# A change to a kernel

A Trainium2 kernel in raw Bass. Each change is traced through the code before it is run; then its result is given, and at the end why.

## The inputs

From the reference program:

~~~python
kernel_name = 'mk_prb_d1_jaxref_r4_e89807'
_drawn_inputs = setup_inputs
def setup_inputs(seed: int=0):
    np.random.seed(seed)
    _w = jnp.asarray
    def _L0_attn_setup():
        import jax, jax.numpy as jnp
        import numpy as np
        B, T, D, H, R = (1, 1024, 256, 16, 64)
        HD = D // H
        STD = 0.02
        def _low_rank_proj(x, a, b):
            mid = jnp.einsum('btd,hdr->bhtr', x, a)
            return jnp.einsum('bhtr,hrd->bhtd', mid, b)
        key = jax.random.key(seed)
        ks = jax.random.split(key, 8)
        return {'hidden_states': jax.random.normal(ks[0], (B, T, D), jnp.float32), 'q_a': STD * jax.random.normal(ks[1], (H, D, R), jnp.float32), 'q_b': STD * jax.random.normal(ks[2], (H, R, HD), jnp.float32), 'k_a': STD * jax.random.normal(ks[3], (H, D, R), jnp.float32), 'k_b': STD * jax.random.normal(ks[4], (H, R, HD), jnp.float32), 'v_w': STD * jax.random.normal(ks[5], (D, D), jnp.float32), 'v_b': jnp.zeros((D,), jnp.float32), 'o_w': STD * jax.random.normal(ks[6], (D, D), jnp.float32), 'o_b': jnp.zeros((D,), jnp.float32)}
    _L0_attn_in = _L0_attn_setup()
    def _L0_ffn_setup():
        import jax, jax.numpy as jnp
        import numpy as np
        N_EXPERT_CAPACITY = 2
        key = jax.random.key(seed)
        k1, k2, k3, k4 = jax.random.split(key, 4)
        B, S, D, E, F = (8, 256, 256, 8, 512)
        x = jax.random.normal(k1, (B, S, D), dtype=jnp.float32)
        choice_w = jax.random.uniform(k2, (E, D), dtype=jnp.float32, minval=-1.0, maxval=1.0) * (1.0 / np.sqrt(D))
        w1 = jax.random.uniform(k3, (E, D, F), dtype=jnp.float32, minval=-1.0, maxval=1.0) * (1.0 / np.sqrt(D))
        w2 = jax.random.uniform(k4, (E, F, D), dtype=jnp.float32, minval=-1.0, maxval=1.0) * (1.0 / np.sqrt(F))
        return {'x': x, 'choice_w': choice_w, 'w1': w1, 'w2': w2}
    _L0_ffn_in = _L0_ffn_setup()
    _d = {'L0_attn_hidden_states': _L0_attn_in['hidden_states'], 'L0_attn_q_a': _L0_attn_in['q_a'], 'L0_attn_q_b': _L0_attn_in['q_b'], 'L0_attn_k_a': _L0_attn_in['k_a'], 'L0_attn_k_b': _L0_attn_in['k_b'], 'L0_attn_v_w': _L0_attn_in['v_w'], 'L0_attn_v_b': _L0_attn_in['v_b'], 'L0_attn_o_w': _L0_attn_in['o_w'], 'L0_attn_o_b': _L0_attn_in['o_b'], 'L0_ffn_choice_w': _L0_ffn_in['choice_w'], 'L0_ffn_w1': _L0_ffn_in['w1'], 'L0_ffn_w2': _L0_ffn_in['w2']}
    _x0 = _d['L0_attn_hidden_states']
    _d['L0_attn_hidden_states'] = jax.random.normal(jax.random.fold_in(jax.random.key(seed), 1), (16, 512, 256), dtype=_x0.dtype)
    del _x0
    return _d
def setup_inputs(seed=0):
    import zlib
    import numpy as np
    out = dict(_drawn_inputs(seed))
    spreads = {'L0_attn_v_b': (0.0, 0.292), 'L0_attn_o_b': (0.0, 0.1)}
    factors = {'L0_attn_q_a': 8.0,
     'L0_attn_q_b': 8.0,
     'L0_attn_k_a': 8.0,
     'L0_attn_k_b': 8.0,
     'L0_attn_v_w': 4.8}
    for name, (base, spread) in spreads.items():
        noise = np.random.default_rng([zlib.crc32(name.encode()), seed]).standard_normal(out[name].shape)
        drawn = base * np.exp(spread * noise) if base else spread * noise
        out[name] = jnp.asarray(drawn.astype(out[name].dtype))
    for name, factor in factors.items():
        out[name] = (out[name] * factor).astype(out[name].dtype)
    return out
~~~

## The kernel

This version passes the check below. Parts that the changes do not touch are left out, as marked.

~~~python
import concourse.bass as bass
from concourse import mybir
from contextlib import ExitStack
B, T, D = 16, 512, 256
H, HD, R = 16, 16, 64
E, F = 8, 512
CAP = T * 2 // E
P = 128
TT, DT, FT = T // P, D // P, F // P
EPS = 1e-5
GH = 4
GB = H // GH
NG = B * GB
UN = 10
TERMS = ((0, 0), (0, 1), (1, 0), (0, 2), (2, 0), (1, 1))
KS = HD * len(TERMS)
SHIFT = 2
NEG = -1e30
GB4 = 4
EG = B // GB4
SCALE = 1.0 / HD ** 0.5
def unit_parts(t, transposed):
    pair, r = divmod(t, 5)
    a, b = 2 * pair, 2 * pair + 1
    parts = [[(a, 3)], [(a, 2), (a, 0)], [(a, 1), (b, 1)], [(b, 3)], [(b, 2), (b, 0)]][r]
    out, col = [], 0
    for h, i in parts:
        out.append((h, 3 - i if transposed else i, col, P * (i + 1)))
        col += P * (i + 1)
    return out
def slot_steps(b, g):
    G = GB * b + g
    put = {t: [] for t in range(UN)}
    if G + 2 < NG:
        put[3].append(("maxt", G + 2, 0))
    for t, j in zip((2, 3, 4, 5), range(TT)):
        put[t].append(("pv", G, j))
    if g == 0:
        if b + 2 < B:
            put[0].append(("xload", b + 2, 0))
            put[9].append(("lnstat", b + 2, 0))
        if b >= 1:
            put[1].append(("yt", b - 1, 0))
            put[4].append(("yt", b - 1, 1))
        if b + 1 < B:
            for t, tt in zip((5, 7, 9), range(TT)):
                put[t].append(("v", b + 1, tt))
    elif g == 1:
        if b >= 1:
            put[0].append(("o", b - 1, 0))
            put[5].append(("o", b - 1, 1))
        if b + 2 < B:
            put[7].append(("lnstat", b + 2, 1))
    elif g == 2:
        put[1].append(("xres", b, 0))
        if b + 1 < B:
            put[0].append(("v", b + 1, 3))
        if b + 2 < B:
            put[0].append(("lnapply", b + 2, 0))
            put[5].append(("xt", b + 2, 0))
            put[6].append(("xt", b + 2, 1))
            put[8].append(("qk", b + 2, 0))
    elif g == 3:
        if b + 2 < B:
            put[0].append(("mid", b + 2, 0))
            for t, mt in zip((1, 5, 7), (1, 2, 3)):
                put[t].append(("qk", b + 2, mt))
                put[t + 2].append(("mid", b + 2, mt))
    put[8].append(("ytr", G, 0))
    out = []
    for t in range(UN):
        out += [("scoret", G + 1, t)] * (G + 1 < NG) + [("score", G + 3, t)] * (G + 3 < NG) + put[t]
    return out
def prologue_steps():
    out = [("xload", 0, 0), ("lnstat", 0, 0), ("lnstat", 0, 1), ("lnapply", 0, 0), ("xload", 1, 0)]
# ... lines 76 to 78 left out
    out += [("wv", dt, 0) for dt in range(DT)]
    for b in range(2):
        if b == 1:
            out += [("lnstat", 1, 0), ("lnstat", 1, 1), ("lnapply", 1, 0)]
        out += [("xt", b, dt) for dt in range(DT)]
        for mt in range(4):
            out += [("qk", b, mt), ("mid", b, mt)]
        if b == 0:
            out += [("v", 0, tt) for tt in range(TT)]
            out += [("wo", dt, 0) for dt in range(DT)]
            out += [("score", 0, t) for t in range(UN)]
    out += [("score", 1, t) for t in range(UN)] + [("maxt", 0, 0)]
    out += [("score", 2, t) for t in range(UN)] + [("maxt", 1, 0)]
    return out + [("scoret", 0, t) for t in range(UN)]
def epilogue_steps():
    return [("yt", B - 1, 0), ("yt", B - 1, 1), ("o", B - 1, 0), ("o", B - 1, 1)]
def pair_steps(i):
    return [s for b in (2 * i, 2 * i + 1) for g in range(GB) for s in slot_steps(b, g)]
def build(nc, x, q_a, q_b, k_a, k_b, v_w, v_b, o_w, o_b, choice_w, w1, w2, out):
    fp32, f32r, bf16 = mybir.dt.float32, mybir.dt.float32r, mybir.dt.bfloat16
    i32, u32 = mybir.dt.int32, mybir.dt.uint32
    ALU, ACT, AX = mybir.AluOpType, mybir.ActivationFunctionType, mybir.AxisListType
    PAIRS = B // 2
    every = prologue_steps() + [s for i in range(PAIRS) for s in pair_steps(i)] + epilogue_steps()
    shared = [s for s in every if s[0] in ("foldt", "fold", "wv", "wo", "xt", "qk", "v", "maxt", "ytr", "yt", "o")]
    unit_of = {s: n for n, s in enumerate(shared)}
    split_of = {s: n for n, s in enumerate(s for s in shared if s[0] in ("fold", "wv", "wo", "xt", "qk", "yt"))}
    U_PAIR, S_PAIR = 44, 16
    for i in range(1, PAIRS - 2):
        for s, z in zip(pair_steps(i), pair_steps(i + 1)):
            assert s not in unit_of or unit_of[z] - unit_of[s] == U_PAIR
            assert s not in split_of or split_of[z] - split_of[s] == S_PAIR
    x_v = x.rearrange("b (t p) d -> b p t d", p=P)
    out_v = out.rearrange("b (t p) d -> b p t d", p=P)
    out_rows = out.rearrange("b t d -> (b t) d")
    xn_dram = nc.dram_tensor("xn_rows", (B * T, D), fp32, kind="Internal").ap()
    xn_v = xn_dram.rearrange("(b t p) d -> b p t d", b=B, p=P)
    ctx = ExitStack()
    with ctx:
        def sem(name):
            return ctx.enter_context(nc.semaphore(name))
        def keep(name, shape, dt):
            return ctx.enter_context(nc.sbuf_tensor(name, shape, dt))
# ... lines 122 to 124 left out
        banks = [ctx.enter_context(nc.psum_tensor(f"bank{i}", [P, 512], fp32)) for i in range(8)]
        with ExitStack() as mem:
            def sb(name, shape, dt):
                return mem.enter_context(nc.sbuf_tensor(name, shape, dt))
# ... lines 129 to 134 left out
            xres = sb("xres", [P, TT, D], fp32)
            xt_hi = sb("xt_hi", [P, DT, T], f32r)
            xt_lo = sb("xt_lo", [P, DT, T], f32r)
# ... lines 138 to 141 left out
            yt_hi = sb("yt_hi", [P, DT, T], f32r)
            yt_lo = sb("yt_lo", [P, DT, T], f32r)
# ... lines 144 to 154 left out
            wqk_hi = sb("wqk_hi", [P, DT, 2 * D], f32r)
            wqk_lo = sb("wqk_lo", [P, DT, 2 * D], f32r)
            wv_hi = sb("wv_hi", [P, DT, D + E], f32r)
            wv_lo = sb("wv_lo", [P, DT, D + E], f32r)
            wo_hi = sb("wo_hi", [P, DT, D], f32r)
            wo_lo = sb("wo_lo", [P, DT, D], f32r)
# ... lines 161 to 190 left out
            score_done = sem("score_done")
# ... lines 192 to 197 left out
            yraw_done = sem("yraw_done")
            rden_done = sem("rden_done")
            xres_in = sem("xres_in")
            xres_done = sem("xres_done")
            out_stored = sem("out_stored")
            SCORE, SCORET, Y, SHARED = banks[0:3], banks[3:5], banks[5], banks[6:8]
            SCORE_BANK = [0, 1, 2, 0, 1, 2, 0, 1, 2, 1]
            SCORE_BACK = [next(d for d in range(1, UN + 1) if SCORE_BANK[k - d] == SCORE_BANK[k]) for k in range(UN)]
            N_CONST = 10
            N_WEIGHTS = 16 * 13
            def program(eng, steps_fn):
                same = lambda value, per_pair: value
                steps_fn(prologue_steps() + pair_steps(0), same)
                with eng.Fori(1, PAIRS - 1) as i:
                    steps_fn(pair_steps(1), lambda value, per_pair: i * per_pair + (value - per_pair))
                steps_fn(pair_steps(PAIRS - 1) + epilogue_steps(), same)
            def bank_of(step):
                return unit_of[step] % 2
            def filled(step, at):
                return at(unit_of[step] // 2 + 1, U_PAIR // 2)
            def emptied(step, at):
                return at(unit_of[step] // 2 + 1, U_PAIR // 2)
            def split(step, at):
                return at(split_of[step] + 1, S_PAIR)
            block = mem.enter_context(nc.Block())
            @block.sync
            def _(sp):
                def steps(todo, at):
                    for step in todo:
                        kind, n, k = step
                        if kind == "xload":
                            if n >= 1:
                                sp.wait_ge(xn_done, at(n, 2))
                                sp.sem_inc(sp_past, 1)
                            sp.dma_start(xln[:], x_v[at(n, 2)]).then_inc(x_in, 16)
                        elif kind == "lnapply":
                            sp.wait_ge(xn_done, at(n + 1, 2))
                            sp.sem_inc(sp_past, 1)
                            sp.dma_start(xn_v[at(n, 2)], xn[:]).then_inc(xn_stored, 16)
                        elif kind == "mid":
                            if n >= 2 and k == 0:
                                sp.wait_ge(scoret_ready, at(UN * GB * (n - 1), 8 * UN))
                                sp.sem_inc(sp_past, 1)
                            sp.wait_ge(lo_done, at(GB * n + k + 1, 2 * GB))
                            side, half = divmod(k, 2)
                            stk = (qstk, kstk)[side][n % 2]
                            for t, term in enumerate(TERMS):
                                sp.dma_start(stk[HD * t:HD * t + HD, 8 * half:8 * half + 8, :],
                                             qk_part[term[side]][:, k, :]).then_inc(stacked[n % 2], 16)
                        elif kind == "xres":
                            if n >= 1:
                                sp.wait_ge(out_stored, at(16 * n, 32))
                                sp.sem_inc(sp_past, 1)
                            sp.dma_start(xres[:], x_v[at(n, 2)]).then_inc(xres_in, 16)
                        elif kind == "o" and k == 1:
                            sp.wait_ge(shared_done[bank_of(step)], emptied(step, at))
                            sp.sem_inc(sp_past, 1)
                            sp.wait_ge(shared_done[bank_of(("o", n, 0))], emptied(("o", n, 0), at))
                            sp.sem_inc(sp_past, 1)
                            sp.dma_start(out_v[at(n, 2)], xres[:]).then_inc(out_stored, 16)
                program(sp, steps)
                sp.wait_ge(xn_stored, 16 * B)
                sp.wait_ge(out_stored, 16 * B)
            @block.gpsimd
            def _(pool):
# ... lines 263 to 282 left out
                def steps(todo, at):
                    for step in todo:
                        kind, n, k = step
                        if kind == "lnstat" and k == 1:
                            pool.wait_ge(mv_done, at(n + 1, 2))
                            if n >= 1:
                                pool.wait_ge(xn_done, at(n, 2))
                            nc.gpsimd.tensor_tensor(vareps[:], meanvar[:, :, 1], eps[:], ALU.add).then_inc(vareps_done, 1)
                            pool.wait_ge(vareps_done, at(n + 1, 2))
                            nc.gpsimd.tensor_tensor(rstd[:], vareps[:], mhalf[:], ALU.pow).then_inc(rstd_done, 1)
                        elif kind == "mid":
                            pool.wait_ge(mid_done, at(GB * n + k + 1, 2 * GB))
                            if n >= 1:
                                pool.wait_ge(stacked[(n - 1) % 2], at(384 * ((n - 1) // 2 + 1), 384))
                            nc.gpsimd.tensor_tensor(qk_part[2][:, k, :], rest[k % 2][:], qk_part[1][:, k, :],
                                                    ALU.subtract).then_inc(lo_done, 1)
                        elif kind == "xres":
                            pool.wait_ge(xres_in, at(16 * (n + 1), 32))
                            if n == 0:
                                pool.wait_ge(weights_in, N_WEIGHTS)
                            nc.gpsimd.tensor_tensor(xres[:], xres[:], ob_all[:].unsqueeze(1).to_broadcast([P, TT, D]),
                                                    ALU.add).then_inc(xres_done, 1)
# ... lines 305 to 382 left out
            def _(dve):
                nc.vector.memset(foldb, 0.0).then_inc(foldb_zero, 1)
                def take_low(step, at, low, whole, high):
                    p = bank_of(step)
                    dve.wait_ge(hi_done, split(step, at))
                    nc.vector.tensor_tensor(low, whole, high, ALU.subtract).then_inc(shared_done[p], 1)
                def steps(todo, at):
                    for step in todo:
# ... lines 391 to 432 left out
                        elif kind == "v":
                            dve.wait_ge(logit_done, at(4 * n + k + 1, 8))
                            nc.vector.tensor_tensor(vaug[n % 2][:, k, :, 0:HD],
                                                    src[:, 0:D].rearrange("p (h j) -> p h j", h=H),
                                                    vb_all[:].rearrange("p (h j) -> p h j", h=H), ALU.add)\
                                .then_inc(shared_done[p], 1)
                        elif kind == "score":
                            u = UN * n + k
                            dve.wait_ge(score_ready, at(u + 1, 8 * UN))
                            if u >= 2:
                                dve.wait_ge(score_done, at(u - 1, 8 * UN))
                            if k == 0 and n >= 2:
                                dve.wait_ge(negmax_done, at(n - 1, 8))
                            dve.sem_inc(dve_past, 1)
                            for h, i, col, width in unit_parts(k, False):
                                last = nc.vector.tensor_tensor_reduce(
                                    out=junk[k % 2][:, col:col + width], in0=SCORE[SCORE_BANK[k]][:, col:col + width],
                                    in1=rowmask[:, T - width:T], scale=1.0, scalar=-3e38, op0=ALU.add, op1=ALU.max,
                                    accum_out=rowmax[n % 2][:, i, h:h + 1])
                            last.then_inc(score_done, 1)
                            if k == UN - 1:
                                if n >= 2:
                                    prev = ("maxt", n - 2, 0)
                                    dve.wait_ge(shared_ready[bank_of(prev)], filled(prev, at))
                                dve.wait_ge(score_done, at(u + 1, 8 * UN))
                                nc.vector.tensor_scalar(negmax[n % 2][:, :, 0, :], rowmax[n % 2][:], -1.0, None, ALU.mult)\
                                    .then_inc(neghi_done, 1)
# ... lines 460 to 463 left out
                        elif kind == "ytr":
                            dve.wait_ge(shared_ready[p], filled(step, at))
                            y4 = src[:].rearrange("p (q h c) -> p q h c", q=TT, h=GH)
                            if n >= 1:
                                prev = ("ytr", n - 1, 0)
                                dve.wait_ge(shared_done[bank_of(prev)], emptied(prev, at))
                            nc.vector.reciprocal(rden[:], y4[:, :, :, HD]).then_inc(rden_done, 1)
                            dve.wait_ge(rden_done, at(n + 1, 8))
                            if n % GB == 0 and n >= GB:
                                prev = ("yt", n // GB - 1, 1)
                                dve.wait_ge(shared_ready[bank_of(prev)], filled(prev, at))
                            g = n % GB
                            nc.vector.tensor_tensor(
                                ytok[:, :, GH * HD * g:GH * HD * (g + 1)].rearrange("p q (h c) -> p q h c", h=GH),
                                y4[:, :, :, 0:HD], rden[:].unsqueeze(3).to_broadcast([P, TT, GH, HD]), ALU.mult)\
                                .then_inc(shared_done[p], 1)
                        elif kind == "o":
                            dve.wait_ge(shared_ready[p], filled(step, at))
                            dve.wait_ge(xres_done, at(n + 1, 2))
                            nc.vector.tensor_tensor(xres[:, 2 * k:2 * k + 2, :],
                                                    src[:].rearrange("p (t d) -> p t d", t=2),
                                                    xres[:, 2 * k:2 * k + 2, :], ALU.add).then_inc(shared_done[p], 1)
                dve.wait_ge(consts, N_CONST)
                program(dve, steps)
            @block.tensor
            def _(pe):
                pe.wait_ge(consts, N_CONST)
                pe.wait_ge(weights_in, N_WEIGHTS)
                def three_passes(dst, left_hi, left_lo, right_hi, right_lo):
                    todo = [(left(dt), right(dt)) for dt in range(DT)
                            for left, right in ((left_hi, right_hi), (left_hi, right_lo), (left_lo, right_hi))]
                    for m, (a, b) in enumerate(todo):
                        last = nc.tensor.matmul(dst, a, b, start=m == 0, stop=m == len(todo) - 1)
                    return last
                def await_units(step, sources, at):
                    other = [s for s in sources if bank_of(s) != bank_of(step)] if step in unit_of else sources
                    for u in range(2):
                        mine = [s for s in other if bank_of(s) == u]
                        if mine:
                            pe.wait_ge(shared_done[u], emptied(max(mine, key=unit_of.get), at))
                def steps(todo, at):
                    for step in todo:
                        kind, n, k = step
                        if step in unit_of:
                            p, dst = bank_of(step), SHARED[bank_of(step)]
                            if unit_of[step] >= 2:
                                pe.wait_ge(shared_done[p], at(unit_of[step] // 2, U_PAIR // 2))
                        if kind == "foldt":
                            w, dt = divmod(n, DT)
                            for c in range(4):
                                h = 2 * (4 * k + c)
                                last = nc.tensor.transpose(dst[:, P * c:P * c + P],
                                                           fold_raw[w][:, dt, h:h + 2, :].rearrange("p h r -> p (h r)"), ident[:])
                            last.then_inc(shared_ready[p], 1)
                        elif kind == "fold":
                            await_units(step, [("foldt", n, half) for half in range(2)], at)
                            for c in range(H // 2):
                                last = nc.tensor.matmul(dst[:, 2 * HD * c:2 * HD * c + 2 * HD],
                                                        fold_t[c // 4][:, P * (c % 4):P * (c % 4) + P],
                                                        foldb[:, n // DT, c, :], start=True, stop=True)
                            last.then_inc(shared_ready[p], 1)
                        elif kind == "wv":
                            for t in range(DT):
                                nc.tensor.transpose(dst[:, P * t:P * t + P], vw_raw[:, t, P * n:P * n + P], ident[:])
                            nc.tensor.transpose(dst[:, D:D + E], choice_raw[:, P * n:P * n + P], ident[0:E, 0:E])\
                                .then_inc(shared_ready[p], 1)
                        elif kind == "wo":
                            for t in range(DT):
                                last = nc.tensor.transpose(dst[:, P * t:P * t + P], ow_raw[:, t, P * n:P * n + P], ident[:])
                            last.then_inc(shared_ready[p], 1)
                        elif kind == "xt":
                            pe.wait_ge(xn_done, at(n + 1, 2))
                            for tt in range(TT):
                                last = nc.tensor.transpose(dst[:, P * tt:P * tt + P], xn[:, tt, P * k:P * k + P], ident[:])
                            last.then_inc(shared_ready[p], 1)
                        elif kind == "qk":
                            await_units(step, [("xt", n, dt) for dt in range(DT)]
                                        + [("fold", w, 0) for w in range(2 * DT) if n == 0], at)
                            cols = slice(P * k, P * k + P)
                            three_passes(dst[:], lambda dt: wqk_hi[:, dt, cols], lambda dt: wqk_lo[:, dt, cols],
                                         lambda dt: xt_hi[:, dt, :], lambda dt: xt_lo[:, dt, :]).then_inc(shared_ready[p], 1)
                        elif kind == "v":
                            await_units(step, [("wv", dt, 0) for dt in range(DT) if n == 0], at)
                            rows = slice(P * k, P * k + P)
                            three_passes(dst[:, 0:D + E], lambda dt: xt_hi[:, dt, rows], lambda dt: xt_lo[:, dt, rows],
                                         lambda dt: wv_hi[:, dt, :], lambda dt: wv_lo[:, dt, :]).then_inc(shared_ready[p], 1)
                        elif kind == "score":
                            u, (b, g) = UN * n + k, divmod(n, GB)
                            if u >= SCORE_BACK[k]:
                                pe.wait_ge(score_done, at(u - SCORE_BACK[k] + 1, 8 * UN))
                            if g == 0 and k == 0:
                                pe.wait_ge(stacked[b % 2], at(384 * (b // 2 + 1), 384))
                            for h, i, col, width in unit_parts(k, False):
                                last = nc.tensor.matmul(SCORE[SCORE_BANK[k]][:, col:col + width],
                                                        qstk[b % 2][0:KS, GH * g + h, P * i:P * i + P],
                                                        kstk[b % 2][0:KS, GH * g + h, 0:width], start=True, stop=True)
                            last.then_inc(score_ready, 1)
                        elif kind == "maxt":
                            pe.wait_ge(negmax_done, at(n + 1, 8))
                            for i in range(TT):
                                last = nc.tensor.transpose(dst[:].bitcast(bf16)[0:2 * GH, P * i:P * i + P],
                                                           negmax[n % 2][:, i, :, :].rearrange("p s h -> p (s h)"), ident_bf[:])
                            last.then_inc(shared_ready[p], 1)
                        elif kind == "scoret":
                            u, (b, g) = UN * n + k, divmod(n, GB)
                            if u >= 2:
                                pe.wait_ge(exp_done, at(u - 1, 8 * UN))
                            if k == 0:
                                pe.wait_ge(max_in[n % 2], at(32 * (n // 2 + 1), 128))
                            for h, j, col, width in unit_parts(k, True):
                                nc.tensor.matmul(SCORET[k % 2][:, col:col + width],
# ... lines 575 to 597 left out
                        elif kind == "ytr":
                            pe.wait_ge(yraw_done, at(n + 1, 8))
                            for i in range(TT):
                                last = nc.tensor.transpose(dst[:, P * i:P * i + P], yraw[n % 2][:, P * i:P * i + P], ident[:])
                            last.then_inc(shared_ready[p], 1)
                        elif kind == "yt":
                            await_units(step, [("ytr", GB * n + g, 0) for g in range(GB)], at)
                            for tt in range(TT):
                                last = nc.tensor.transpose(dst[:, P * tt:P * tt + P], ytok[:, tt, P * k:P * k + P], ident[:])
                            last.then_inc(shared_ready[p], 1)
                        elif kind == "o":
                            await_units(step, [("yt", n, dt) for dt in range(DT)]
                                        + [("wo", dt, 0) for dt in range(DT) if n == 0], at)
                            for t in range(2):
                                rows = slice(P * (2 * k + t), P * (2 * k + t) + P)
                                last = three_passes(dst[:, D * t:D * t + D], lambda dt: yt_hi[:, dt, rows],
                                                    lambda dt: yt_lo[:, dt, rows], lambda dt: wo_hi[:, dt, :],
                                                    lambda dt: wo_lo[:, dt, :])
                            last.then_inc(shared_ready[p], 1)
                program(pe, steps)
        experts(nc, sem, ident, logits, banks, xn_dram, out_rows, w1, w2)
def expert_steps(e):
    out = []
    for grp in range(EG):
        n = EG * e + grp
        out += [("h", n, ft) for ft in range(FT)]
        if grp == EG - 1 and e + 1 < E:
            out.append(("w1", e + 1, 0))
        if n + 1 < E * EG:
            out += [("pick", n + 1, dt) for dt in range(DT)]
        if n + 3 < E * EG:
            out.append(("gather", n + 3, 0))
        out += [("down", n, j) for j in range(GB4 // 2)]
        if grp == EG - 1 and e + 1 < E:
            out.append(("w2", e + 1, 0))
    return out
def experts(nc, sem, ident, logits, banks, xn_dram, out_rows, w1, w2):
    fp32, f32r = mybir.dt.float32, mybir.dt.float32r
    i32, u32 = mybir.dt.int32, mybir.dt.uint32
    ALU, ACT, AX = mybir.AluOpType, mybir.ActivationFunctionType, mybir.AxisListType
    BE = B * E
# ... lines 639 to 643 left out
    with ExitStack() as mem:
        def sb(name, shape, dt):
            return mem.enter_context(nc.sbuf_tensor(name, shape, dt))
# ... lines 647 to 654 left out
        rows = sb("rows", [P, B, E], u32)
# ... lines 656 to 667 left out
        PICK, UP, DOWN = banks[0:2], banks[2:6], banks[6:8]
# ... lines 669 to 683 left out
        def program(eng, steps_fn):
            same = lambda value, per_expert: value
            steps_fn(start_steps + expert_steps(0), same)
            with eng.Fori(1, E - 1) as e:
                steps_fn(expert_steps(1), lambda value, per_expert: e * per_expert + (value - per_expert))
            steps_fn(expert_steps(E - 1), same)
# ... lines 690 to 692 left out
            def steps(todo, at):
                for kind, n, k in todo:
                    if kind == "w1":
                        if n >= 1:
                            sp.wait_ge(w1_done, at(n, 1))
                            sp.sem_inc(sp_past, 1)
                        sp.dma_start(w1_raw[:], w1_v[at(n, 1)]).then_inc(w1_in, 16)
                    elif kind == "w2":
                        if n >= 1:
                            sp.wait_ge(w2_done, at(n, 1))
                            sp.sem_inc(sp_past, 1)
                        sp.dma_start(w2_raw[:], w2_v[at(n, 1)]).then_inc(w2_in, 16)
            def ahead(todo, at):
                steps([(kind, n, k) for kind, n, k in todo if kind in ("w1", "w2")], at)
# ... lines 707 to 710 left out
            def steps(todo, at):
                for kind, n, k in todo:
                    grp = n % EG
                    if kind == "gather":
                        pool.wait_ge(sel_done, at(n + 1, EG))
                        if n >= 2:
                            pool.wait_ge(pick_ready, at(DT * (n - 1), EG * DT))
                        pool.sem_inc(pool_past, 1)
                        for j in range(GB4):
                            nc.gpsimd.indirect_dma_start(
                                out=picked[n % 2][:, j, :], out_offset=None, in_=xn_dram,
                                in_offset=bass.IndirectOffsetOnAxis(ap=row_sel[grp][:, j, :], axis=0)).then_inc(gathered[grp], 16)
                    elif kind == "down" and k == GB4 // 2 - 1:
                        pool.wait_ge(mixed_done, at((GB4 // 2) * (n + 1), EG * GB4 // 2))
                        if n >= EG:
                            pool.wait_ge(added[grp], at(16 * GB4 * (n // EG), 16 * GB4))
                        pool.sem_inc(pool_past, 1)
                        for j in range(GB4):
                            nc.gpsimd.indirect_dma_start(
                                out=out_rows, out_offset=bass.IndirectOffsetOnAxis(ap=row_sel[grp][:, j, :], axis=0),
                                in_=mixed[n % 2][:, j, :], in_offset=None, compute_op=ALU.add).then_inc(added[grp], 16)
# ... lines 732 to 740 left out
            def steps(todo, at):
                for kind, n, k in todo:
                    if kind == "w1":
                        act.wait_ge(w1_in, at(16 * (n + 1), 16))
                        if n >= 1:
                            act.wait_ge(up_ready, at(FT * EG * n, FT * EG))
                        nc.scalar.activation(w1_hi[:], w1_raw[:], ACT.Copy).then_inc(w1_high, 1)
                    elif kind == "w2":
                        act.wait_ge(w2_in, at(16 * (n + 1), 16))
                        if n >= 1:
                            act.wait_ge(down_ready, at(GB4 // 2 * EG * n, GB4 // 2 * EG))
                        nc.scalar.activation(w2_hi[:], w2_raw[:], ACT.Copy).then_inc(w2_high, 1)
                    elif kind == "pick":
                        act.wait_ge(pick_ready, at(DT * n + k + 1, DT * EG))
                        nc.scalar.activation(pt_hi[:, k, :], PICK[k][:], ACT.Copy).then_inc(pick_hi, 1)
                    elif kind == "h":
                        act.wait_ge(up_ready, at(FT * n + k + 1, FT * EG))
                        if FT * n + k >= 2:
                            act.wait_ge(hid_done, at(FT * n + k - 1, FT * EG))
                        nc.scalar.activation(hid[k % 2][:], UP[k][:], ACT.Silu).then_inc(silu_done, 1)
# ... lines 761 to 764 left out
            def then(ins):
                count[0] += 1
                ins.then_inc(gate_step, 1)
                dve.wait_ge(gate_step, count[0])
# ... lines 769 to 794 left out
            def steps(todo, at):
                for kind, n, k in todo:
                    grp = n % EG
                    if kind == "w1":
                        dve.wait_ge(w1_high, at(n + 1, 1))
                        nc.vector.tensor_tensor(w1_lo[:], w1_raw[:], w1_hi[:], ALU.subtract).then_inc(w1_done, 1)
                    elif kind == "w2":
                        dve.wait_ge(w2_high, at(n + 1, 1))
                        nc.vector.tensor_tensor(w2_lo[:], w2_raw[:], w2_hi[:], ALU.subtract).then_inc(w2_done, 1)
                    elif kind == "gather":
                        if n >= EG:
                            dve.wait_ge(added[grp], at(16 * GB4 * (n // EG), 16 * GB4))
                        of = slice(GB4 * grp, GB4 * grp + GB4)
                        e = at(n // EG, 1)
                        nc.vector.tensor_copy(gate_sel[grp][:], gates[:, of, bass.ds(e, 1)])
                        nc.vector.tensor_copy(row_sel[grp][:], rows[:, of, bass.ds(e, 1)]).then_inc(sel_done, 1)
                    elif kind == "pick":
                        dve.wait_ge(pick_hi, at(DT * n + k + 1, DT * EG))
                        nc.vector.tensor_tensor(pt_lo[:, k, :], PICK[k][:], pt_hi[:, k, :], ALU.subtract).then_inc(pick_done, 1)
                    elif kind == "h":
                        u = FT * n + k
                        dve.wait_ge(silu_done, at(u + 1, FT * EG))
                        nc.vector.tensor_copy(hid_hi[:, k, :], hid[k % 2][:]).then_inc(hid_high, 1)
                        dve.wait_ge(hid_high, at(u + 1, FT * EG))
                        nc.vector.tensor_tensor(hid_lo[:, k, :], hid[k % 2][:], hid_hi[:, k, :], ALU.subtract).then_inc(hid_done, 1)
                    elif kind == "down":
                        u = GB4 // 2 * n + k
                        dve.wait_ge(down_ready, at(u + 1, GB4 // 2 * EG))
                        dve.wait_ge(sel_done, at(n + 1, EG))
                        if n >= 2 and k == 0:
                            dve.wait_ge(added[(n - 2) % EG], at(16 * GB4 * ((n - 2) // EG + 1), 16 * GB4))
                        for t in range(2):
                            j = 2 * k + t
                            last = nc.vector.tensor_scalar(mixed[n % 2][:, j, :], DOWN[k][:, D * t:D * t + D],
                                                           gate_sel[grp][:, j, :], None, ALU.mult)
                        last.then_inc(mixed_done, 1)
# ... lines 831 to 841 left out
            def steps(todo, at):
                for kind, n, k in todo:
                    if kind == "pick":
                        if k == 0:
                            pe.wait_ge(gathered[n % EG], at(16 * GB4 * (n // EG + 1), 16 * GB4))
                        if n >= 1:
                            pe.wait_ge(pick_done, at(DT * (n - 1) + k + 1, DT * EG))
                        for j in range(GB4):
                            last = nc.tensor.transpose(PICK[k][:, P * j:P * j + P], picked[n % 2][:, j, P * k:P * k + P], ident[:])
                        last.then_inc(pick_ready, 1)
                    elif kind == "h":
                        u = FT * n + k
                        if k == 0:
                            pe.wait_ge(pick_done, at(DT * (n + 1), DT * EG))
                            if n % EG == 0:
                                pe.wait_ge(w1_done, at(n // EG + 1, 1))
                        if n >= 1:
                            pe.wait_ge(silu_done, at(u - FT + 1, FT * EG))
                        f = slice(P * k, P * k + P)
                        todo_mm = [(a[:, dt, f], b[:, dt, :]) for dt in range(DT)
                                   for a, b in ((w1_hi, pt_hi), (w1_hi, pt_lo), (w1_lo, pt_hi))]
                        for m, (a, b) in enumerate(todo_mm):
                            last = nc.tensor.matmul(UP[k][:], a, b, start=m == 0, stop=m == len(todo_mm) - 1)
                        last.then_inc(up_ready, 1)
                    elif kind == "down":
                        u = GB4 // 2 * n + k
                        if k == 0:
                            pe.wait_ge(hid_done, at(FT * (n + 1), FT * EG))
                            if n % EG == 0:
                                pe.wait_ge(w2_done, at(n // EG + 1, 1))
                        if n >= 1:
                            pe.wait_ge(mixed_done, at(u - 1, GB4 // 2 * EG))
                        for t in range(2):
                            r = slice(P * (2 * k + t), P * (2 * k + t) + P)
                            todo_mm = [(a[:, ft, r], b[:, ft, :]) for ft in range(FT)
                                       for a, b in ((hid_hi, w2_hi), (hid_hi, w2_lo), (hid_lo, w2_hi))]
                            for m, (a, b) in enumerate(todo_mm):
                                last = nc.tensor.matmul(DOWN[k][:, D * t:D * t + D], a, b, start=m == 0, stop=m == len(todo_mm) - 1)
                        last.then_inc(down_ready, 1)
            program(pe, steps)
_INS = ["L0_attn_hidden_states", "L0_attn_q_a", "L0_attn_q_b", "L0_attn_k_a", "L0_attn_k_b", "L0_attn_v_w",
        "L0_attn_v_b", "L0_attn_o_w", "L0_attn_o_b", "L0_ffn_choice_w", "L0_ffn_w1", "L0_ffn_w2"]
def kernel(**inputs):
# ... lines 885 to 889 left out
    for name in _INS:
        a = np.ascontiguousarray(inputs[name])
        arrays[f"in_{name}"] = a
        args.append(nc.dram_tensor(f"in_{name}", a.shape, mybir.dt.from_np(a.dtype), kind="ExternalInput").ap())
    out = nc.dram_tensor("out_rows", (B, T, D), mybir.dt.float32, kind="ExternalOutput").ap()
# ... lines 895 to 898 left out
~~~

## The check

Each version is built for the chip and then run in the instruction-level simulator with its race detector on. The run must end, and the outputs must be finite and agree with the reference within bounds. A version can fail by a data race, a semaphore race, a deadlock, NaN or inf, wrong values, a read of memory that it has not written, or a refusal by the build. The simulator fills memory that was never written with NaN and refuses most reads of bytes that still belong to an earlier tile.

## Change 1, to the kernel above

~~~diff
--- before.py
+++ after.py
@@ -31,42 +31,47 @@
 def slot_steps(b, g):
     G = GB * b + g
     put = {t: [] for t in range(UN)}
-    if G + 2 < NG:
-        put[3].append(("maxt", G + 2, 0))
     for t, j in zip((2, 3, 4, 5), range(TT)):
         put[t].append(("pv", G, j))
+    if G + 2 < NG:
+        put[4].append(("maxt", G + 2, 0))
     if g == 0:
         if b + 2 < B:
             put[0].append(("xload", b + 2, 0))
             put[9].append(("lnstat", b + 2, 0))
+        if b >= 1 and b + 1 < B:
+            put[1].append(("mid", b + 1, 3))
+        if b + 1 < B:
+            for t, tt in zip((0, 1, 6), range(TT)):
+                put[t].append(("v", b + 1, tt))
         if b >= 1:
-            put[1].append(("yt", b - 1, 0))
-            put[4].append(("yt", b - 1, 1))
+            put[8].append(("yt", b - 1, 0))
+            put[9].append(("yt", b - 1, 1))
+    elif g == 1:
         if b + 1 < B:
-            for t, tt in zip((5, 7, 9), range(TT)):
-                put[t].append(("v", b + 1, tt))
-    elif g == 1:
+            put[0].append(("v", b + 1, 3))
         if b >= 1:
-            put[0].append(("o", b - 1, 0))
-            put[5].append(("o", b - 1, 1))
+            for t, tt in zip((1, 6, 8, 9), range(TT)):
+                put[t].append(("o", b - 1, tt))
         if b + 2 < B:
-            put[7].append(("lnstat", b + 2, 1))
+            put[2].append(("lnstat", b + 2, 1))
+            put[8].append(("lnapply", b + 2, 0))
     elif g == 2:
         put[1].append(("xres", b, 0))
-        if b + 1 < B:
-            put[0].append(("v", b + 1, 3))
         if b + 2 < B:
-            put[0].append(("lnapply", b + 2, 0))
-            put[5].append(("xt", b + 2, 0))
-            put[6].append(("xt", b + 2, 1))
+            put[0].append(("xt", b + 2, 0))
+            put[1].append(("xt", b + 2, 1))
+            put[6].append(("qk_first", b + 2, 0))
             put[8].append(("qk", b + 2, 0))
-    elif g == 3:
-        if b + 2 < B:
-            put[0].append(("mid", b + 2, 0))
-            for t, mt in zip((1, 5, 7), (1, 2, 3)):
-                put[t].append(("qk", b + 2, mt))
-                put[t + 2].append(("mid", b + 2, mt))
-    put[8].append(("ytr", G, 0))
+            put[9].append(("qk_first", b + 2, 1))
+    elif g == 3 and b + 2 < B:
+        put[0] += [("qk", b + 2, 1), ("mid", b + 2, 0)]
+        put[1].append(("qk_first", b + 2, 2))
+        put[2].append(("mid", b + 2, 1))
+        put[6].append(("qk", b + 2, 2))
+        put[8] += [("qk_first", b + 2, 3), ("mid", b + 2, 2)]
+        put[9].append(("qk", b + 2, 3))
+    put[7].append(("ytr", G, 0))
     out = []
     for t in range(UN):
         out += [("scoret", G + 1, t)] * (G + 1 < NG) + [("score", G + 3, t)] * (G + 3 < NG) + put[t]
@@ -82,7 +87,7 @@
             out += [("lnstat", 1, 0), ("lnstat", 1, 1), ("lnapply", 1, 0)]
         out += [("xt", b, dt) for dt in range(DT)]
         for mt in range(4):
-            out += [("qk", b, mt), ("mid", b, mt)]
+            out += [("qk_first", b, mt), ("qk", b, mt), ("mid", b, mt)]
         if b == 0:
             out += [("v", 0, tt) for tt in range(TT)]
             out += [("wo", dt, 0) for dt in range(DT)]
@@ -91,7 +96,7 @@
     out += [("score", 2, t) for t in range(UN)] + [("maxt", 1, 0)]
     return out + [("scoret", 0, t) for t in range(UN)]
 def epilogue_steps():
-    return [("yt", B - 1, 0), ("yt", B - 1, 1), ("o", B - 1, 0), ("o", B - 1, 1)]
+    return [("yt", B - 1, 0), ("yt", B - 1, 1), *[("o", B - 1, tt) for tt in range(TT)]]
 def pair_steps(i):
     return [s for b in (2 * i, 2 * i + 1) for g in range(GB) for s in slot_steps(b, g)]
 def build(nc, x, q_a, q_b, k_a, k_b, v_w, v_b, o_w, o_b, choice_w, w1, w2, out):
@@ -103,7 +108,7 @@
     shared = [s for s in every if s[0] in ("foldt", "fold", "wv", "wo", "xt", "qk", "v", "maxt", "ytr", "yt", "o")]
     unit_of = {s: n for n, s in enumerate(shared)}
     split_of = {s: n for n, s in enumerate(s for s in shared if s[0] in ("fold", "wv", "wo", "xt", "qk", "yt"))}
-    U_PAIR, S_PAIR = 44, 16
+    U_PAIR, S_PAIR = 48, 16
     for i in range(1, PAIRS - 2):
         for s, z in zip(pair_steps(i), pair_steps(i + 1)):
             assert s not in unit_of or unit_of[z] - unit_of[s] == U_PAIR
@@ -201,8 +206,11 @@
             xres_done = sem("xres_done")
             out_stored = sem("out_stored")
             SCORE, SCORET, Y, SHARED = banks[0:3], banks[3:5], banks[5], banks[6:8]
-            SCORE_BANK = [0, 1, 2, 0, 1, 2, 0, 1, 2, 1]
-            SCORE_BACK = [next(d for d in range(1, UN + 1) if SCORE_BANK[k - d] == SCORE_BANK[k]) for k in range(UN)]
+            FIRST, PER_PAIR = UN * 3, UN * GB * 2
+            def score_bank(u):
+                return (u if u < FIRST else (u - FIRST) % PER_PAIR) % 3
+            def score_back(u):
+                return next(d for d in range(1, 6) if score_bank(u - d) == score_bank(u))
             N_CONST = 10
             N_WEIGHTS = 16 * 13
             def program(eng, steps_fn):
@@ -249,10 +257,10 @@
                                 sp.wait_ge(out_stored, at(16 * n, 32))
                                 sp.sem_inc(sp_past, 1)
                             sp.dma_start(xres[:], x_v[at(n, 2)]).then_inc(xres_in, 16)
-                        elif kind == "o" and k == 1:
+                        elif kind == "o" and k == TT - 1:
                             sp.wait_ge(shared_done[bank_of(step)], emptied(step, at))
                             sp.sem_inc(sp_past, 1)
-                            sp.wait_ge(shared_done[bank_of(("o", n, 0))], emptied(("o", n, 0), at))
+                            sp.wait_ge(shared_done[bank_of(("o", n, TT - 2))], emptied(("o", n, TT - 2), at))
                             sp.sem_inc(sp_past, 1)
                             sp.dma_start(out_v[at(n, 2)], xres[:]).then_inc(out_stored, 16)
                 program(sp, steps)
@@ -446,7 +454,7 @@
                             dve.sem_inc(dve_past, 1)
                             for h, i, col, width in unit_parts(k, False):
                                 last = nc.vector.tensor_tensor_reduce(
-                                    out=junk[k % 2][:, col:col + width], in0=SCORE[SCORE_BANK[k]][:, col:col + width],
+                                    out=junk[k % 2][:, col:col + width], in0=SCORE[score_bank(UN * n + k)][:, col:col + width],
                                     in1=rowmask[:, T - width:T], scale=1.0, scalar=-3e38, op0=ALU.add, op1=ALU.max,
                                     accum_out=rowmax[n % 2][:, i, h:h + 1])
                             last.then_inc(score_done, 1)
@@ -480,9 +488,7 @@
                         elif kind == "o":
                             dve.wait_ge(shared_ready[p], filled(step, at))
                             dve.wait_ge(xres_done, at(n + 1, 2))
-                            nc.vector.tensor_tensor(xres[:, 2 * k:2 * k + 2, :],
-                                                    src[:].rearrange("p (t d) -> p t d", t=2),
-                                                    xres[:, 2 * k:2 * k + 2, :], ALU.add).then_inc(shared_done[p], 1)
+                            nc.vector.tensor_tensor(xres[:, k, :], src[:, 0:D], xres[:, k, :], ALU.add).then_inc(shared_done[p], 1)
                 dve.wait_ge(consts, N_CONST)
                 program(dve, steps)
             @block.tensor
@@ -495,6 +501,12 @@
                     for m, (a, b) in enumerate(todo):
                         last = nc.tensor.matmul(dst, a, b, start=m == 0, stop=m == len(todo) - 1)
                     return last
+                def qk_passes(dst, mt, dt):
+                    cols = slice(P * mt, P * mt + P)
+                    for m, (a, b) in enumerate(((wqk_hi, xt_hi), (wqk_hi, xt_lo), (wqk_lo, xt_hi))):
+                        last = nc.tensor.matmul(dst, a[:, dt, cols], b[:, dt, :],
+                                                start=dt == 0 and m == 0, stop=dt == DT - 1 and m == 2)
+                    return last
                 def await_units(step, sources, at):
                     other = [s for s in sources if bank_of(s) != bank_of(step)] if step in unit_of else sources
                     for u in range(2):
@@ -504,9 +516,11 @@
                 def steps(todo, at):
                     for step in todo:
                         kind, n, k = step
+                        if kind == "qk_first":
+                            step = ("qk", n, k)
                         if step in unit_of:
                             p, dst = bank_of(step), SHARED[bank_of(step)]
-                            if unit_of[step] >= 2:
+                            if unit_of[step] >= 2 and kind != "qk":
                                 pe.wait_ge(shared_done[p], at(unit_of[step] // 2, U_PAIR // 2))
                         if kind == "foldt":
                             w, dt = divmod(n, DT)
@@ -536,12 +550,12 @@
                             for tt in range(TT):
                                 last = nc.tensor.transpose(dst[:, P * tt:P * tt + P], xn[:, tt, P * k:P * k + P], ident[:])
                             last.then_inc(shared_ready[p], 1)
-                        elif kind == "qk":
+                        elif kind == "qk_first":
                             await_units(step, [("xt", n, dt) for dt in range(DT)]
                                         + [("fold", w, 0) for w in range(2 * DT) if n == 0], at)
-                            cols = slice(P * k, P * k + P)
-                            three_passes(dst[:], lambda dt: wqk_hi[:, dt, cols], lambda dt: wqk_lo[:, dt, cols],
-                                         lambda dt: xt_hi[:, dt, :], lambda dt: xt_lo[:, dt, :]).then_inc(shared_ready[p], 1)
+                            qk_passes(dst[:], k, 0)
+                        elif kind == "qk":
+                            qk_passes(dst[:], k, 1).then_inc(shared_ready[p], 1)
                         elif kind == "v":
                             await_units(step, [("wv", dt, 0) for dt in range(DT) if n == 0], at)
                             rows = slice(P * k, P * k + P)
@@ -549,12 +563,12 @@
                                          lambda dt: wv_hi[:, dt, :], lambda dt: wv_lo[:, dt, :]).then_inc(shared_ready[p], 1)
                         elif kind == "score":
                             u, (b, g) = UN * n + k, divmod(n, GB)
-                            if u >= SCORE_BACK[k]:
-                                pe.wait_ge(score_done, at(u - SCORE_BACK[k] + 1, 8 * UN))
+                            if u >= 3:
+                                pe.wait_ge(score_done, at(u - score_back(u) + 1, 8 * UN))
                             if g == 0 and k == 0:
                                 pe.wait_ge(stacked[b % 2], at(384 * (b // 2 + 1), 384))
                             for h, i, col, width in unit_parts(k, False):
-                                last = nc.tensor.matmul(SCORE[SCORE_BANK[k]][:, col:col + width],
+                                last = nc.tensor.matmul(SCORE[score_bank(UN * n + k)][:, col:col + width],
                                                         qstk[b % 2][0:KS, GH * g + h, P * i:P * i + P],
                                                         kstk[b % 2][0:KS, GH * g + h, 0:width], start=True, stop=True)
                             last.then_inc(score_ready, 1)
@@ -608,12 +622,9 @@
                         elif kind == "o":
                             await_units(step, [("yt", n, dt) for dt in range(DT)]
                                         + [("wo", dt, 0) for dt in range(DT) if n == 0], at)
-                            for t in range(2):
-                                rows = slice(P * (2 * k + t), P * (2 * k + t) + P)
-                                last = three_passes(dst[:, D * t:D * t + D], lambda dt: yt_hi[:, dt, rows],
-                                                    lambda dt: yt_lo[:, dt, rows], lambda dt: wo_hi[:, dt, :],
-                                                    lambda dt: wo_lo[:, dt, :])
-                            last.then_inc(shared_ready[p], 1)
+                            rows = slice(P * k, P * k + P)
+                            three_passes(dst[:, 0:D], lambda dt: yt_hi[:, dt, rows], lambda dt: yt_lo[:, dt, rows],
+                                         lambda dt: wo_hi[:, dt, :], lambda dt: wo_lo[:, dt, :]).then_inc(shared_ready[p], 1)
                 program(pe, steps)
         experts(nc, sem, ident, logits, banks, xn_dram, out_rows, w1, w2)
 def expert_steps(e):
~~~

### Trace

1. The hunks in diff order.
- `slot_steps`: maxt moves to t=4, and `v` to g0 t=0, 1, 6 and g1 t=0. `yt` moves to g0 t=8, 9 and `o` becomes four steps in g1. `lnstat` 1, `lnapply` and `xt` come earlier. `qk` splits into `qk_first` and `qk`, mid 3 slides into the next batch, and `ytr` moves to t=7.
- `prologue_steps` and `epilogue_steps`: the same split of `qk`, and four `o` steps.
- `U_PAIR` goes from 44 to 48.
- `SCORE_BANK` and `SCORE_BACK` become `score_bank(u)` and `score_back(u)` over banks 0-2.
- sync `o`: the store comes after k=3 and waits for o 3 and o 2.
- vector: `score` uses the new bank function. `o` adds one [P, 256] row block of `xres`.
- tensor: `qk_passes` is new, the `shared_done` wait moves to `qk_first`, and `score` and `o` are altered.

2. Unit counts. Per batch in the steady state there are v 4, xt 2, qk 4, maxt 4, ytr 4, yt 2 and o 4, which makes 24, or 48 per pair. Split steps are xt 2 + qk 4 + yt 2 = 8, or 16 per pair. Both constants agree, and 24 is even, so bank parity repeats from batch to batch. `qk_first` is not in `shared`, so it takes no unit.

3. Score banks. Does the period match the loop body? `pair_steps(1)` has G=8..15, so its scores are n=11..18 and u=110..189, which is exactly 80 values starting at 30+80.
- At u=110 the bank is 0, and u=108 has (78)%3=0, so back is 2 and the wait is `score_done` >= 109.
- At u=111 the bank is 1, and u=109 has 79%3=1, so back is 2.
- At u=112 the bank is 2, and u=107 has 77%3=2, so back is 5, inside `range(1, 6)`.
- At u=30 all of 27, 28 and 29 are u%3, so back is 3.
- The vector side reads with the same function. In the dynamic loop the bank is the traced one, and (u-30)%80 is the same for every trip. The banks agree on both engines.

4. Split qk. Can another unit enter its bank between the two halves? Take slot g2 with xt0 = unit N. Then xt1 is N+1, maxt (t4) N+2, ytr (t7) N+3 and qk0 (t8) N+4.
- `qk_first` 0 at t6 waits for the previous unit of its bank, N+2, which was issued at t4. The ytr at t7 uses the other bank.
- `qk_first` 1 at t9 is unit N+5. Its predecessor is N+3, from t7, and qk1 follows in g3 t0.
- In g3, maxt is N+6 (t4), qk2 N+7 (t6), ytr N+8 (t7) and qk3 N+9 (t9). `qk_first` 2 at t1 waits for N+5, issued at t0, and maxt N+6 is in the other bank. `qk_first` 3 at t8 waits for N+7, issued at t6.
- The accumulation flags give start on dt 0, m 0 only and stop on dt 1, m 2. No other start falls in that bank, so the `has_written` bits stay set between the halves.

5. `xt_hi`/`xt_lo` reuse. v(b+1,3) is at g1 t0 and xt(b+2,0) at g2 t0. Whatever rewrites `xt_hi` follows the `shared_ready` of the new transpose. The Trainium skill says that matmuls start and complete in program order, so the v reads are over by then. The part that writes `xt_hi` is left out.

6. `o` in quarters. On sync, k=3 waits for o 3 and o 2, which lie in different banks or later in the same one. o 0 and o 1 precede them on the vector queue. The stored rows 0..3 of `xres` are all covered by `xres[:, k, :]`. The addend `src[:, 0:D]` is the [P, 256] fp32 PSUM operand, and it is the only PSUM input. xres(b) at g2 t1 comes after the o store at g1 t9 on the sync queue. This part holds.

7. `yt` against `ytr`. `ytok` is one buffer. In the passing code yt(b-1, ·) came at g0 t1 and t4, before ytr(4b) at t8. Now ytr(4b) comes at t7, and yt(b-1,0) and yt(b-1,1) at t8 and t9. Is anything written for that order? The vector `ytr` branch has:
`if n % GB == 0 and n >= GB:`
`prev = ("yt", n // GB - 1, 1)`
`dve.wait_ge(shared_ready[bank_of(prev)], filled(prev, at))`
This wait now names a transpose that lies later in the step list. The `ytr` increment of `shared_done[p]` is on the tensor_tensor after it.

8. First trip through it, slot b=1, g=0, G=4, in the straight-line `pair_steps(0)`. The shared units are v(2,0) at t0, v(2,1) at t1, maxt(6) at t4, v(2,2) at t6, ytr(4) = U at t7, yt(0,0) = U+1 at t8 and yt(0,1) = U+2 at t9.
- Vector at ytr(4) needs `shared_ready[U%2]` >= (U+2)//2+1 = U//2+2. The tensor engine's ytr(4) brings it to U//2+1. The last increment comes only from the tensor engine's yt(0,1).
- Tensor at yt(0,1) runs `pe.wait_ge(shared_done[p], at(unit_of[step] // 2, ...))` with value U//2+1 on the same bank. Only U//2 units of that bank precede ytr(4), so the missing increment is the vector's for ytr(4).
- That increment sits behind the wait just named. Each waits for the other.

9. Could another engine supply either increment? `shared_ready` is raised by tensor steps alone. The printed vector `ytr` branch raises the `shared_done` of ytr after its multiply, and a second increment for one unit would break all counts. The b=0 trip (n=0) skips the wait because n >= GB is false, so the run gets past it.

10. Does the tensor engine reach yt(0,1) at all? Score t8 needs score t5 done and score t9 needs t6 done, both before ytr in the vector's list. If scoret or another step stalls first, the engine is stuck earlier and nothing improves. The cycle does not depend on the schedule.

11. Remaining places. mid(b+1,3) at g0 t1 comes before score(b+1's first group) at g1 t0, where the tensor engine waits for `stacked` at 384 per batch. At g3 t0, qk1 now precedes mid 0, where mid 0 used to come first. The scalar and vector branches for these steps are left out, so nothing is decided there.

12. Weighing. The score banks, the split accumulation and the quartered `o` all hold. The moved `yt` steps close a cycle between the vector queue at ytr(4) and the tensor queue at yt(0,1), through bank parity U and U+2. It is certain on every schedule and met in batch 1. The unseen qk/mid buffering is the only rival, and only as a possibility. The forecast is a run that never ends.

Verdict before the run: it deadlocks (chance of passing: 3 in 100).

### Result

The version deadlocked.

~~~text
DeadlockException: Deadlock detected!
simulate(): machine quiescent with 7 timeline(s) still parked — deadlock:
  Core 0: PE waits for ACT, ACT waits for PE.
  The program has branches, so an instruction said to be still to come may never run.
  Core 0: PE is stuck at I-4786 (EventSemaphore, just before kernel.py:620): shared_done0 (Sem115) is 28 and must be >= 29. ACT I-923 (Activation, kernel.py:373) would add 1, but comes 27 instructions after I-874, where ACT is stuck; 51 more instructions would add to it.
  Core 0: ACT is stuck at I-874 (Activation, kernel.py:356): shared_ready0 (Sem113) is 29 and must be >= 30. PE I-4790 (Matmult, kernel.py:620) would add 1, but comes 4 instructions after I-4786, where PE is stuck; 50 more instructions would add to it.
  Core 0: PL is stuck at I-459 (EventSemaphore, just before kernel.py:298): mv_done (Sem108) is 3 and must be >= 4. DVE I-2416 (BNStatsAggregate, kernel.py:411) would add 1, but comes 39 instructions after I-2366, where DVE is stuck; 2 more instructions would add to it.
  Core 0: DVE is stuck at I-2366 (TensorTensor, kernel.py:484): shared_ready0 (Sem113) is 29 and must be >= 30. PE I-4790 (Matmult, kernel.py:620) would add 1, but comes 4 instructions after I-4786, where PE is stuck; 50 more instructions would add to it.
  Core 0: SP is stuck at I-159 (EventSemaphore, just before kernel.py:244): xn_done (Sem111) is 3 and must be >= 4. DVE I-2461 (TensorScalarPtr, kernel.py:420) would add 1, but comes 75 instructions after I-2366, where DVE is stuck; 2 more instructions would add to it.
~~~

## Trying a fix

Steps 7 and 8 found this. The vector engine's `shared_ready0` >= 30 at line 484 is `ytr` 4 (unit 56) awaiting `yt` (0, 1) (unit 58); the tensor engine's `shared_done0` >= 29 at line 620 is that `yt` awaiting unit 56. Placing `ytr` after both `yt` steps also preserves `ytok`.

~~~diff
--- before.py
+++ after.py
@@ -72,5 +72,5 @@
         put[8] += [("qk_first", b + 2, 3), ("mid", b + 2, 2)]
         put[9].append(("qk", b + 2, 3))
-    put[7].append(("ytr", G, 0))
+    put[9 if g == 0 else 7].append(("ytr", G, 0))
     out = []
     for t in range(UN):
~~~

In slot g = 0 the units become `yt` 0, `yt` 1, `ytr`, so the vector wait names a transpose already behind it in the list, and `ytok` is read before it is overwritten. `U_PAIR` stays 48 and `S_PAIR` 16, since only the order changes. The remaining risk is a second fault in left-out scalar or vector guards for the moved `v`, `mid` and `qk` steps, which the early deadlock could have hidden. A pass is more likely than not. Chance of passing: 77 in 100.

The patched version passed the check.

The pass confirms that listing `ytr` behind both `yt` steps removes the deadlock; it tests no other hunk alone, and the patched version was not run on a chip. The patch cures the fault: the wait on `yt` stays and now names an earlier step. It gives up `ytr` at t 7 in slots with g = 0, where it goes to t 9. Listing both `yt` steps at t 6 or earlier would also put them before `ytr`.

## Why change 1 failed

The deciding rule is in the code: a unit may be filled only after the previous unit of its bank is emptied, and that emptying must not await the later fill. Before the change, list order protected these lines: `yt` stood at t 1 and 4, and `ytr` at t 8. These are semaphore waits on in-order queues, so a chip would hang too (not run).

The trace in hindsight. Step 8 decided the case, with step 7 quoting the wait, and both hold. Step 9's claim that the b=0 trip passes fits the stall. The message's first line names PE and ACT where the trace named vector and tensor. ACT I-874 awaits the same count as the vector engine, likely as another reader of that `yt` unit; its lines are left out. The DVE entry bears out the vector half, and the printed code shows that the increment PE lacks is that same multiply's. Steps 5 and 11 left the `xt_hi` writer and the qk/mid buffering to left-out lines; the patched version keeps the split qk and the moved mids, so the simulator accepts them. It also keeps the score banks and the four `o` steps of steps 3 and 6.

To carry over. When a schedule change moves steps that share alternating banks, look up each wait that names a step of another kind and check that this step still comes earlier in the list. If it is now later, follow what that step needs before it can run, the emptying of its bank's previous unit included. There is a cycle if any of it comes behind the wait on the waiting engine's queue, directly or through other engines.
